# A change to a kernel

A Trainium2 kernel in Tile for eight cores. Each change is traced through the code before it is run; then its result is given, and at the end why.

## The inputs

From the reference program:

~~~python
kernel_name = 'mk_decoder_postln_d1_seqx_r4_aa685f'
~~~

The reference program's inputs, by name, type and shape, before any split over the cores:

~~~text
x: bfloat16 [8, 256, 512]
ctx_2048: bfloat16 [8, 256, 512]
mask_Bx1x2048_fk1: bfloat16 [8, 1, 512]
L0_attn_Wq: bfloat16 [512, 512]
L0_attn_Wk: bfloat16 [512, 512]
L0_attn_Wv: bfloat16 [512, 512]
L0_attn_Wu: bfloat16 [512, 512]
L0_attn_Wo: bfloat16 [512, 512]
L0_xattn_Wq: bfloat16 [256, 256]
L0_xattn_bq: bfloat16 [256]
L0_xattn_Wk: bfloat16 [256, 256]
L0_xattn_bk: bfloat16 [256]
L0_xattn_Wv: bfloat16 [256, 256]
L0_xattn_bv: bfloat16 [256]
L0_ffn_router_weight: bfloat16 [16, 512]
L0_ffn_router_bias: bfloat16 [16]
L0_ffn_gate_up_proj: bfloat16 [16, 512, 1024]
L0_ffn_gate_up_proj_bias: bfloat16 [16, 1024]
L0_ffn_down_proj: bfloat16 [16, 512, 512]
L0_ffn_down_proj_bias: bfloat16 [16, 512]
~~~

## The kernel

This version passes the check below. Lines that stand in the diff are not repeated here, as marked.

~~~python
# ... lines 1 to 7 stand in the diff
AX = mybir.AxisListType
GROUPS = [list(range(8))]
def input_shard_spec():
    a = ("core_a", "core_b", "hbm")
    return {
# ... lines 13 to 22 stand in the diff
    blk = (p[:, None] // 32 == p[None, :] // 32) / 32.0
    o = np.arange(128)
    seln = []
    for b in range(2):
        head = 4 * b + p // 32
# ... lines 28 to 34 stand in the diff
    table = nc.inline_tensor(const_table(), name="ctab")
    V, A, G, T, S = nc.vector, nc.scalar, nc.gpsimd, nc.tensor, nc.sync
    with tc.sbuf_pool(name="w", bufs=1) as W:
        def tile(shape, dt=BF, name=None):
# ... lines 39 to 50 stand in the diff
            return t
        wk = load_w(S, "L0_attn_Wk")
# ... lines 53 to 59 stand in the diff
        for n in ("k", "q", "v"):
            xw[n] = tile([128, 2, 256], name="xw" + n)
            S.dma_start(out=xw[n][:], in_=ins["L0_xattn_W" + n][:, :].rearrange("(i p) c -> p i c", p=128))
        wo = load_w(S, "L0_attn_Wo")
        brow = tile([1, 3, 256], name="brow")
        for i, n in enumerate(("q", "k", "v")):
            G.dma_start(out=brow[:, i, :], in_=ins["L0_xattn_b" + n][:].unsqueeze(0))
        smp = tile([128, 4], name="smp")
        G.dma_start(out=smp[:], in_=ins["mask_Bx1x2048_fk1"][0, 0, :].rearrange("(c p) -> p c", p=128))
        tmb = tile([128, 512], name="tmb")
        G.dma_start(out=tmb[:], in_=ins["mask_Bx1x2048_fk1"][0, 0, :].partition_broadcast(128))
        rw = tile([16, 512], name="rw")
# ... lines 72 to 92 stand in the diff
        wvt = tile([128, 2, 256], name="wvt")
        vaug = tile([128, 4, 16, 32], name="vaug")
        V.memset(vaug[:], 0.0)
        baug = tile([1, 2, 16, 32], name="baug")
        G.memset(baug[:], 0.0)
        def layernorm(pool, src, out, tag):
            st = pool.tile([128, 6], F32, name="st" + tag)
# ... lines 100 to 109 stand in the diff
        qsb = tile([128, 4, 512], name="qsb")
        with tc.sbuf_pool(name="pa", bufs=1) as PA, tc.psum_pool(name="psa", bufs=1) as PS:
            def tr(name):
                return PS.tile([128, 1024], BF, name=name, tag="tr", bufs=2)
            def mm(name):
                return PS.tile([128, 512], F32, name=name, tag="mm", bufs=6)
            pw = mm("pwarm")
            for i in range(9):
                T.matmul(pw[:], lhsT=warm[:, :128], rhs=warm[:], start=True, stop=True)
            xT = PA.tile([128, 4, 256], BF, name="xT")
            for a in range(2):
                p = tr("pxT")
                for k in range(4):
                    T.transpose(p[:, k * 128:(k + 1) * 128], xs[:, a, k::4], ident)
                V.tensor_copy(xT[:, :, a * 128:(a + 1) * 128], p[:, :512].rearrange("p (k t) -> p k t", k=4))
            kk = PA.tile([128, 2, 512], BF, name="kk")
            vv = PA.tile([128, 2, 512], BF, name="vv")
            su = PA.tile([128, 2, 512], F32, name="su")
            qT = PA.tile([128, 4, 256], BF, name="qT")
            def proj(w, a):
                p = mm("pproj")
                for k in range(4):
                    T.matmul(p[:], lhsT=xT[:, k, a * 128:(a + 1) * 128], rhs=w[:, k, :], start=(k == 0), stop=(k == 3))
                return p
            for a in range(2):
                p = proj(wk, a)
                V.tensor_scalar(kk[:, a], p[:], 0.0, None, ALU.max)
            for a in range(2):
                p = proj(wv, a)
                A.activation(vv[:, a], p[:], ACT.Copy)
            for a in range(2):
                p = proj(wu, a)
                A.activation(su[:, a], p[:], ACT.Silu)
            for mp in range(2):
                p = mm("pq")
                for mi in range(2):
                    m = 2 * mp + mi
                    for k in range(4):
                        T.matmul(p[:, mi * 256:(mi + 1) * 256], lhsT=wq[:, k, m * 128:(m + 1) * 128], rhs=xT[:, k, :], start=(k == 0), stop=(k == 3))
                qv = p[:].rearrange("p (m t) -> p m t", m=2)
                if mp == 0:
                    V.tensor_scalar(qT[:, 0:2], qv, 0.0, None, ALU.max)
                else:
                    A.activation(qT[:, 2:4], qv, ACT.Relu)
            pk = mm("pkv")
            for m in range(4):
                for a in range(2):
                    T.matmul(pk[:, m * 128:(m + 1) * 128], lhsT=kk[:, a, m * 128:(m + 1) * 128], rhs=vv[:, a, m * 128:(m + 1) * 128], start=(a == 0), stop=(a == 1))
            kvb = PA.tile([128, 4, 128], BF, name="kvb")
            V.tensor_tensor(kvb[:], pk[:].rearrange("p (m n) -> p m n", m=4), blk.unsqueeze(1).to_broadcast([128, 4, 128]), ALU.mult)
            for n in ("k", "q", "v"):
                p = tr("pw")
                for a in range(2):
                    for i in range(2):
                        T.transpose(p[:, (a * 2 + i) * 128:(a * 2 + i + 1) * 128], xw[n][:, i, a * 128:(a + 1) * 128], ident)
                if n == "v":
                    A.activation(wvt[:], p[:, :512].rearrange("p (a o) -> p a o", a=2), ACT.Copy)
                else:
                    A.activation(waug[n][:, :, :, :16], p[:, :512].rearrange("p (a h d) -> p a h d", a=2, h=16), ACT.Copy, scale=(0.25 if n == "q" else 1.0))
            V.tensor_scalar(baug[:, 0, :, :16], brow[:, 0, :].rearrange("p (h d) -> p h d", h=16), 0.25, None, ALU.mult)
            V.tensor_copy(baug[:, 1, :, :16], brow[:, 1, :].rearrange("p (h d) -> p h d", h=16))
            pb = mm("pb")
            for i in range(2):
                for g in range(4):
                    T.matmul(pb[:, i * 4 + g:i * 4 + g + 1], lhsT=baug[:, i, 4 * g:4 * g + 4, :].rearrange("p h d -> p (h d)"), rhs=ones[:, 0:1], start=True, stop=True)
            bqk = tile([128, 8], F32, name="bqk")
            V.tensor_copy(bqk[:], pb[:, :8])
            for g in range(4):
                p = mm("pkg")
                for a in range(2):
                    T.matmul(p[:], lhsT=waug["k"][:, a, 4 * g:4 * g + 4, :].rearrange("p h d -> p (h d)"), rhs=cx[:, a, :], start=(a == 0), stop=(a == 1))
                V.tensor_scalar(ksb[:, g], p[:], bqk[:, 4 + g:5 + g], None, ALU.add)
            smf = tile([128, 4], F32, name="smf")
            V.tensor_copy(smf[:], smp[:])
            for c in range(4):
                p = mm("pv")
                for a in range(2):
                    T.matmul(p[:, :256], lhsT=cx[:, a, c * 128:(c + 1) * 128], rhs=wvt[:, a, :], start=(a == 0), stop=False)
                T.matmul(p[:, :256], lhsT=ones[:, :128], rhs=brow[:, 2, :], start=False, stop=True)
                V.tensor_scalar(vaug[:, c, :, :16], p[:, :256].rearrange("p (h d) -> p h d", h=16), smf[:, c:c + 1], None, ALU.mult)
                V.tensor_copy(vaug[:, c, :, 16:17], smp[:, c:c + 1].unsqueeze(1).to_broadcast([128, 16, 1]))
            y = PA.tile([128, 2, 512], BF, name="y")
            yT = PA.tile([128, 4, 256], BF, name="yT")
            ms = PA.tile([128, 2, 16], F32, name="ms")
            rn = PA.tile([128, 2, 16], F32, name="rn")
            yu = PA.tile([128, 2, 512], BF, name="yu")
            for a in range(2):
                p = mm("po")
                for m in range(4):
                    T.matmul(p[:, m * 128:(m + 1) * 128], lhsT=qT[:, m, a * 128:(a + 1) * 128], rhs=kvb[:, m, :], start=True, stop=True)
                sq = PA.tile([128, 512], F32, name="sq", bufs=2)
                A.activation(sq[:], p[:], ACT.Square)
                V.tensor_tensor(yu[:, a], p[:], su[:, a], ALU.mult)
                V.tensor_reduce(ms[:, a], sq[:].rearrange("p (h d) -> p h d", h=16), AX.X, ALU.add)
                V.tensor_scalar(ms[:, a], ms[:, a], 1.0 / 32, 1e-24, ALU.mult, ALU.max)
                nr = PA.tile([128, 16], F32, name="nr", bufs=2)
                A.activation(nr[:], ms[:, a], ACT.Sqrt)
                V.reciprocal(rn[:, a], nr[:])
                V.tensor_tensor(y[:, a].rearrange("p (h d) -> p h d", h=16), yu[:, a].rearrange("p (h d) -> p h d", h=16), rn[:, a].unsqueeze(2).to_broadcast([128, 16, 32]), ALU.mult)
                pt = tr("pyT")
                for k in range(4):
                    T.transpose(pt[:, k * 128:(k + 1) * 128], y[:, a, k::4], ident)
                A.activation(yT[:, :, a * 128:(a + 1) * 128], pt[:, :512].rearrange("p (k t) -> p k t", k=4), ACT.Copy)
            for a in range(2):
                p = mm("pz")
                for k in range(4):
                    T.matmul(p[:], lhsT=yT[:, k, a * 128:(a + 1) * 128], rhs=wo[:, k, :], start=(k == 0), stop=(k == 3))
                xr = PA.tile([128, 512], F32, name="xr", bufs=2)
                V.tensor_tensor(xr[:], p[:], xs[:, a], ALU.add)
                layernorm(PA, xr[:], x1b[:, a], "a%d" % a)
            for g in range(4):
                p = mm("pqg")
                for a in range(2):
                    T.matmul(p[:], lhsT=waug["q"][:, a, 4 * g:4 * g + 4, :].rearrange("p h d -> p (h d)"), rhs=x1b[:, a, :], start=(a == 0), stop=(a == 1))
                V.tensor_scalar(qsb[:, g], p[:], bqk[:, g:g + 1], None, ALU.add)
        x2b = tile([128, 2, 512], name="x2b")
        osb = tile([128, 4, 512], name="osb")
        with tc.sbuf_pool(name="pb", bufs=1) as PB, tc.psum_pool(name="psb", bufs=1, reuse_waits="tile") as PS:
            def finish(o):
                on_act = o == 1
                pd = PS.tile([128, 4, 8], F32, name="pd", tag="po", bufs=2)
                for c in range(4):
                    for b in range(2):
                        T.matmul(pd[:, c, 4 * b:4 * b + 4], lhsT=osb[:, 2 * o + b, c * 128:(c + 1) * 128], rhs=e4, start=True, stop=True)
                de = PB.tile([128, 4, 8], F32, name="de", bufs=2)
                V.tensor_scalar(de[:], pd[:], 1e-30, None, ALU.max)
                rd = PB.tile([128, 4, 8], F32, name="rd", bufs=2)
                V.reciprocal(rd[:], de[:])
                rw_ = PB.tile([128, 4, 8, 16], BF, name="rw_", bufs=2)
                V.tensor_copy(rw_[:], rd[:].unsqueeze(3).to_broadcast([128, 4, 8, 16]))
                pn = PS.tile([128, 512], F32, name="pn", tag="po", bufs=2)
                for b in range(2):
                    T.matmul(pn[:], lhsT=seln[b], rhs=osb[:, 2 * o + b], start=(b == 0), stop=(b == 1))
                ns = PB.tile([128, 512], F32, name="ns", bufs=2)
                if on_act:
                    A.activation(ns[:], pn[:], ACT.Copy)
                else:
                    V.tensor_copy(ns[:], pn[:])
                pr = PS.tile([128, 512], F32, name="prd", tag="po", bufs=2)
                for c in range(4):
                    T.matmul(pr[:, c * 128:(c + 1) * 128], lhsT=rw_[:, c].rearrange("p h d -> p (h d)"), rhs=ident, start=True, stop=True)
                at = PB.tile([128, 512], F32, name="at", bufs=2)
                V.tensor_tensor(at[:], pr[:], ns[:], ALU.mult)
                V.tensor_tensor(at[:], at[:], x1b[:, o], ALU.add)
                layernorm(PB, at[:], x2b[:, o], "b%d" % o)
            units = [(g, c, j) for g in range(4) for c in range(4) for j in range(4)]
            po = {}
            for i in range(0, 64, 3):
                us = units[i:i + 3]
                pe = PS.tile([128, 3, 512], F32, name="pe", bufs=2)
                for n, (g, c, j) in enumerate(us):
                    r = slice(32 * j, 32 * j + 32)
                    T.matmul(pe[:, n], lhsT=ksb[r, g, c * 128:(c + 1) * 128], rhs=qsb[r, g, :], start=True, stop=True)
                ex = PB.tile([128, 3, 512], BF, name="ex", bufs=4)
                A.activation(ex[:, :len(us)], pe[:, :len(us)], ACT.Exp)
                for n, (g, c, j) in enumerate(us):
                    r = slice(32 * j, 32 * j + 32)
                    if c == 0 and j == 0:
                        po[g] = PS.tile([128, 512], F32, name="po", tag="po", bufs=2)
                    T.matmul(po[g][r, :], lhsT=vaug[:, c, 4 * g + j, :], rhs=ex[:, n], start=(c == 0), stop=(c == 3))
                    if c == 3 and j == 3:
# ... lines 271 to 281 stand in the diff
            for k in range(4):
                T.transpose(pr[:, k * 16:(k + 1) * 16], rw[:, k::4], ident[:16, :16])
            V.tensor_copy(rwT[:], pr[:].rearrange("p (k e) -> p k e", k=4))
            for a in range(2):
# ... lines 286 to 385 stand in the diff
~~~

## The check

Each version is built for the chip and then run in the instruction-level simulator with its race detector on. The run must end, and the outputs must be finite and agree with the reference within bounds. A version can fail by a data race, a semaphore race, a deadlock, NaN or inf, wrong values, a read of memory that it has not written, or a refusal by the build. The simulator fills memory that was never written with NaN and refuses most reads of bytes that still belong to an earlier tile. Tile gives a tile its slot at its first write; tiles of one tag take their slots in the order in which the code first writes them, while other ready work may be reordered; a deadlock over slots is found when the kernel is built.

## Change 1, to the kernel above

~~~diff
--- before.py
+++ after.py
@@ -1,7 +1,11 @@
 import numpy as np
 import ml_dtypes
+import concourse.bass as bass
 from concourse import mybir
+from concourse.libnrt import PhysicalAddress, get_dma_mask_from_physical
+from concourse.replica_groups import logical_to_physical_core_id
 BF = mybir.dt.bfloat16
+I32 = mybir.dt.int32
 F32 = mybir.dt.float32
 ACT = mybir.ActivationFunctionType
 ALU = mybir.AluOpType
@@ -13,10 +17,18 @@
         "x": (a, None, None),
         "ctx_2048": (a, None, None),
         "mask_Bx1x2048_fk1": (a, None, None),
-        "L0_ffn_gate_up_proj": (a, None, None),
-        "L0_ffn_gate_up_proj_bias": (a, None),
-        "L0_ffn_down_proj": (a, None, None),
+        "L0_ffn_gate_up_proj": ("hbm", None, None),
+        "L0_ffn_gate_up_proj_bias": ("hbm", None),
+        "L0_ffn_down_proj": ("hbm", None, None),
     }
+def routes(arm, r):
+    base = arm.logical - arm.logical % 8
+    src = arm.pa.phys
+    dst = logical_to_physical_core_id(base + r, arm.node_id_4)
+    pa = PhysicalAddress.from_phys(dst, node_id=arm.node_id_4)
+    there = get_dma_mask_from_physical(src, dst)
+    back = get_dma_mask_from_physical(dst, src)
+    return dict(pid=pa.pnc, routing_id=pa.rid, dma_engine_mask=there), bin(back).count("1")
 def const_table():
     p = np.arange(128)
     ident = np.eye(128)
@@ -28,7 +40,11 @@
         d = p % 32
         seln.append(((o[None, :] == (head * 16 + d)[:, None]) & (d < 16)[:, None]) * 1.0)
     e4 = (p[:, None] == 32 * np.arange(4)[None, :] + 16) * 1.0
-    return np.concatenate([ident, blk, *seln, e4], axis=1).astype(ml_dtypes.bfloat16)
+    um = (p[:, None] < p[None, :]) * 1.0 - 1.0
+    iota = np.broadcast_to(p[None, :], (128, 128))
+    tb = np.tile(np.arange(4), 8)
+    vals = np.stack([np.broadcast_to(p[:, None], (128, 32)), np.broadcast_to(tb[None, :] + 1, (128, 32)), np.zeros((128, 32))], axis=2)
+    return np.concatenate([ident, blk, *seln, e4, um, iota, vals.reshape(128, 96)], axis=1).astype(ml_dtypes.bfloat16)
 def kernel(tc, ins, outs):
     nc = tc.nc
     pid = nc.vector.partition_id()
@@ -39,12 +55,14 @@
             return W.tile(shape, dt, name=name)
         xs = tile([128, 2, 512], name="xs")
         S.dma_start(out=xs[:], in_=ins["x"][0].rearrange("(a p) f -> p a f", p=128))
-        ct = tile([128, 516], name="ct")
+        ct = tile([128, 868], name="ct")
         A.dma_start(out=ct[:, 0:128], in_=table[:, 0:128])
         ident = ct[:, 0:128]
         blk = ct[:, 128:256]
         seln = [ct[:, 256:384], ct[:, 384:512]]
         e4 = ct[:, 512:516]
+        um = ct[:, 516:644]
+        iota = ct[:, 644:772]
         def load_w(eng, key):
             t = tile([128, 4, 512], name=key)
             eng.dma_start(out=t[:], in_=ins[key][:, :].rearrange("(p k) n -> p k n", k=4))
@@ -53,7 +71,7 @@
         wv = load_w(A, "L0_attn_Wv")
         wu = load_w(S, "L0_attn_Wu")
         wq = load_w(A, "L0_attn_Wq")
-        S.dma_start(out=ct[:, 128:516], in_=table[:, 128:516])
+        S.dma_start(out=ct[:, 128:868], in_=table[:, 128:868])
         cx = tile([128, 2, 512], name="cx")
         S.dma_start(out=cx[:], in_=ins["ctx_2048"][0].rearrange("(a p) f -> p a f", p=128))
         xw = {}
@@ -72,21 +90,21 @@
         G.dma_start(out=rw[:], in_=ins["L0_ffn_router_weight"][:, :])
         rb = tile([1, 16], name="rb")
         G.dma_start(out=rb[:], in_=ins["L0_ffn_router_bias"][:].unsqueeze(0))
-        gub = tile([128, 2, 4, 2], name="gub")
-        G.dma_start(out=gub[:], in_=ins["L0_ffn_gate_up_proj_bias"][:, :].rearrange("e (p m t) -> p e m t", m=4, t=2))
+        gub = tile([8, 1024], name="gub")
+        G.dma_start(out=gub[:], in_=ins["L0_ffn_gate_up_proj_bias"][:, :])
         db = tile([16, 512], name="db")
         G.dma_start(out=db[:], in_=ins["L0_ffn_down_proj_bias"][:, :])
-        wgu = tile([128, 2, 4, 1024], name="wgu")
-        wdn = tile([128, 2, 4, 512], name="wdn")
-        for e in range(2):
+        wgu = tile([128, 8, 4, 1024], name="wgu")
+        wdn = tile([128, 8, 4, 512], name="wdn")
+        for e in range(8):
             S.dma_start(out=wgu[:, e], in_=ins["L0_ffn_gate_up_proj"][e].rearrange("(p k) n -> p k n", k=4))
             S.dma_start(out=wdn[:, e], in_=ins["L0_ffn_down_proj"][e].rearrange("(p k) n -> p k n", k=4))
         warm = tile([128, 512], name="warm")
         V.memset(warm[:], 0.0)
         ones = tile([1, 512], name="ones")
         G.memset(ones[:], 1.0)
-        eps = tile([128, 1], F32, name="eps")
-        G.memset(eps[:], 1e-5)
+        mhalf = tile([128, 1], F32, name="mhalf")
+        G.memset(mhalf[:], -0.5)
         waug = {n: tile([128, 2, 16, 32], name="waug" + n) for n in ("q", "k")}
         for n in ("q", "k"):
             V.memset(waug[n][:], 0.0)
@@ -100,10 +118,9 @@
             V.bn_stats(st[:], src)
             mv = pool.tile([128, 2], F32, name="mv" + tag)
             V.bn_aggr(mv[:], st[:])
-            ve = pool.tile([128, 1], F32, name="ve" + tag)
-            A.activation(ve[:], mv[:, 1:2], ACT.Sqrt, bias=eps[:])
             rs = pool.tile([128, 1], F32, name="rs" + tag)
-            V.reciprocal(rs[:], ve[:])
+            G.tensor_scalar(rs[:], mv[:, 1:2], 1e-5, None, ALU.add)
+            G.tensor_tensor(rs[:], rs[:], mhalf[:], ALU.pow)
             V.tensor_scalar(out, src, mv[:, 0:1], rs[:], ALU.subtract, ALU.mult)
         x1b = tile([128, 2, 512], name="x1b")
         ksb = tile([128, 4, 512], name="ksb")
@@ -271,11 +288,44 @@
                         V.tensor_tensor(osb[:, g], po[g][:], tmb[:], ALU.mult)
                         if g % 2 == 1:
                             finish(g // 2)
-        xall = tile([128, 8, 1024], name="xall")
-        sall = tile([128, 8, 32], F32, name="sall")
+        NT, NTM = 11, 20
+        xd = nc.dram_tensor("xd", [512, 512], BF)
+        zd = nc.dram_tensor("zd", [1280, 512], BF)
+        zero = tile([128, 1, 512], name="zero")
+        G.memset(zero[:], 0.0)
+        S.dma_start(out=zd[:, :].rearrange("(p a) f -> p a f", p=128), in_=zero[:].to_broadcast([128, 10, 512]))
+        onesq = tile([128, 128], name="onesq")
+        G.memset(onesq[:], 1.0)
+        one32 = tile([128, 32], F32, name="one32")
+        G.memset(one32[:], 1.0)
+        lgx = tile([128, 2, 20], F32, name="lgx")
+        G.memset(lgx[:], -3e38)
+        t8 = tile([128, 2, 8], F32, name="t8")
+        inc_ = tile([128, 33], F32, name="inc_")
+        G.memset(inc_[:], 0.0)
+        be = tile([128, 9], F32, name="be")
+        G.memset(be[:], 0.0)
+        vals = ct[:, 772:868].rearrange("p (i v) -> p i v", v=3)
+        pf = tile([128, 1], F32, name="pf")
+        V.tensor_copy(pf[:], vals[:, 0, 0:1])
+        hoff = tile([128, 1], F32, name="hoff")
+        V.tensor_scalar(hoff[:], pf[:], 64.0, 640.0, ALU.is_ge, ALU.mult)
+        V.tensor_scalar(hoff[:], hoff[:], -128.0, None, ALU.add)
+        dump = tile([128, 1], F32, name="dump")
+        V.tensor_scalar(dump[:], pf[:], 640.0, None, ALU.add)
+        iota64 = tile([128, 2 * NTM], F32, name="iota64")
+        V.tensor_scalar(iota64[:], iota[:, :2 * NTM], 64.0, None, ALU.mult)
+        gv = gub[:].rearrange("e (n t) -> e n t", t=2)
+        V.tensor_scalar(gv[:, :, 1], gv[:, :, 1], 1.0, None, ALU.add)
+        dbs = tile([16, 512], name="dbs")
+        V.tensor_scalar(dbs[:], db[:], 1.702, None, ALU.mult)
         xT2 = tile([128, 4, 256], name="xT2")
         sc = tile([128, 2, 16], F32, name="sc")
+        sp = tile([128, 2, 16], F32, name="sp")
         scT = tile([16, 256], name="scT")
+        mysc = tile([128, 8, 4], F32, name="mysc")
+        half = (pid & 1) * 8
+        S.dma_start(out=xd[0:256, :].rearrange("(a p) f -> p a f", p=128), in_=x2b[:])
         with tc.sbuf_pool(name="pc", bufs=1) as PC, tc.psum_pool(name="psc", bufs=1) as PS:
             rwT = PC.tile([128, 4, 16], BF, name="rwT")
             pr = PS.tile([128, 64], BF, name="pr")
@@ -286,100 +336,228 @@
                 p = PS.tile([128, 512], BF, name="pxT2", bufs=2)
                 for k in range(4):
                     T.transpose(p[:, k * 128:(k + 1) * 128], x2b[:, a, k::4], ident)
-                V.tensor_copy(xT2[:, :, a * 128:(a + 1) * 128], p[:].rearrange("p (k t) -> p k t", k=4))
-            with tc.collective(replica_groups=GROUPS, shared_outs=[xall[:]], sems=1) as cc:
-                (r,) = cc.sems
-                inc = cc.remote_dma_broadcast_einops(xall[:], xT2[:].rearrange("p k t -> p (k t)"), remote_sem=r, repeat="R p f -> S p R f")
-                cc.wait_inc(r, inc, acquire=[xall[:]])
-            for a in range(2):
-                pl = PS.tile([128, 16], F32, name="pl", bufs=2)
+                if a == 0:
+                    V.tensor_copy(xT2[:, :, a * 128:(a + 1) * 128], p[:].rearrange("p (k t) -> p k t", k=4))
+                else:
+                    A.activation(xT2[:, :, a * 128:(a + 1) * 128], p[:].rearrange("p (k t) -> p k t", k=4), ACT.Copy)
+            pl = PS.tile([128, 2, 16], F32, name="pl")
+            for a in range(2):
+                T.matmul(pl[:, a], lhsT=ones[:, :128], rhs=rb[:], start=True, stop=False)
                 for k in range(4):
-                    T.matmul(pl[:], lhsT=xT2[:, k, a * 128:(a + 1) * 128], rhs=rwT[:, k, :], start=(k == 0), stop=False)
-                T.matmul(pl[:], lhsT=ones[:, :128], rhs=rb[:], start=False, stop=True)
-                lg = PC.tile([128, 16], F32, name="lg", bufs=2)
-                V.tensor_copy(lg[:], pl[:])
-                t8 = PC.tile([128, 8], F32, name="t8", bufs=2)
-                V.max(t8[:], lg[:])
-                nm = PC.tile([128, 1], F32, name="nm", bufs=2)
-                V.tensor_scalar(nm[:], t8[:, 0:1], -1.0, None, ALU.mult)
-                ee = PC.tile([128, 16], F32, name="ee", bufs=2)
-                A.activation(ee[:], lg[:], ACT.Exp, bias=nm[:])
-                em = PC.tile([128, 16], F32, name="em", bufs=2)
-                sm = PC.tile([128, 1], F32, name="sm", bufs=2)
-                V.scalar_tensor_tensor(em[:], lg[:], t8[:, 3:4], ee[:], ALU.is_ge, ALU.mult, accum_out=sm[:])
-                rs = PC.tile([128, 1], F32, name="rsm", bufs=2)
-                V.reciprocal(rs[:], sm[:])
-                V.tensor_scalar(sc[:, a], em[:], rs[:], None, ALU.mult)
-                scb = PC.tile([128, 16], BF, name="scb", bufs=2)
-                V.tensor_copy(scb[:], sc[:, a])
-                ps = PS.tile([16, 128], BF, name="ps", bufs=1)
-                T.transpose(ps[:], scb[:], ident)
-                V.tensor_copy(scT[:, a * 128:(a + 1) * 128], ps[:])
-            with tc.collective(replica_groups=GROUPS, shared_outs=[sall[:]], sems=1) as cc:
-                (r,) = cc.sems
-                inc = cc.remote_dma_broadcast_einops(sall[:], sc[:].rearrange("p a e -> p (a e)"), remote_sem=r, repeat="R p f -> S p R f")
-                cc.wait_inc(r, inc, acquire=[sall[:]])
-        z = tile([128, 8, 2, 512], name="z")
-        mysc = tile([128, 16, 2], F32, name="mysc")
-        V.tensor_copy(mysc[:], sall[:].rearrange("p r (a e) -> p (r a) e", a=2)[:, :, bass_ds(pid * 2, 2)])
-        gl = tile([128, 2, 4, 2], F32, name="gl")
-        V.tensor_copy(gl[:], gub[:])
-        lim = tile([128, 2, 4], F32, name="lim")
-        lim2 = tile([128, 2, 4], F32, name="lim2")
-        up1 = tile([128, 2, 4], F32, name="up1")
-        V.tensor_scalar(lim[:], gl[:, :, :, 1], -1.0, 7.0, ALU.mult, ALU.add)
-        V.tensor_scalar(lim2[:], gl[:, :, :, 1], -1.0, -7.0, ALU.mult, ALU.add)
-        V.tensor_scalar(up1[:], gl[:, :, :, 1], 1.0, None, ALU.add)
+                    T.matmul(pl[:, a], lhsT=xT2[:, k, a * 128:(a + 1) * 128], rhs=rwT[:, k, :], start=False, stop=(k == 3))
+            V.tensor_copy(lgx[:, :, :16], pl[:])
+            for a in range(2):
+                V.max(t8[:, a], lgx[:, a, :16])
+            nm = PC.tile([128, 2], F32, name="nm")
+            V.tensor_scalar(nm[:], t8[:, :, 0], -1.0, None, ALU.mult)
+            V.memset(t8[:, :, 4:8], -3e38)
+            ee = PC.tile([128, 2, 16], F32, name="ee")
+            mr = PC.tile([128, 2, 20], F32, name="mr")
+            em = PC.tile([128, 2, 16], F32, name="em")
+            sm = PC.tile([128, 2], F32, name="sm")
+            for a in range(2):
+                A.activation(ee[:, a], lgx[:, a, :16], ACT.Exp, bias=nm[:, a:a + 1])
+                V.match_replace(mr[:, a], t8[:, a], lgx[:, a], 3e38)
+            for a in range(2):
+                V.scalar_tensor_tensor(em[:, a], mr[:, a, :16], 1e38, ee[:, a], ALU.is_ge, ALU.mult, accum_out=sm[:, a:a + 1])
+            rs = PC.tile([128, 2], F32, name="rsm")
+            V.reciprocal(rs[:], sm[:])
+            V.tensor_tensor(sc[:], em[:], rs[:].unsqueeze(2).to_broadcast([128, 2, 16]), ALU.mult)
+            scb_ = tile([128, 2, 16], name="scb")
+            G.tensor_copy(scb_[:], sc[:])
+            V.tensor_copy(mysc[:, :, 0:2].rearrange("p e t -> p t e"), sc[:, :, bass.ds(half, 8)])
+            dead = PC.tile([128, 1], F32, name="dead")
+            A.activation(dead[:], ee[:, 0, 0:1], ACT.Silu)
+            with tc.collective(replica_groups=GROUPS, shared_outs=[xd[:, :], sp[:]], sems=3) as cc:
+                sx, ss, sq_ = cc.sems
+                passed = cc.remote_sem_update_broadcast(sq_).ins
+                for arm in tc.SwitchCoreId([mybir.EngineType.Pool]):
+                    rt, n = routes(arm, (arm.logical % 8) ^ 1)
+                    cc.remote_dma(xd[256:512, :].rearrange("(a p) f -> p a f", p=128), x2b[:], remote_sem=sx, **rt)
+                    cc.remote_dma(sp[:].rearrange("p a e -> p (a e)"), sc[:].rearrange("p a e -> p (a e)"), remote_sem=ss, **rt)
+                    cc.wait_inc(ss, n, acquire=[sp[:]])
+                    cc.wait_inc(sx, n, acquire=[xd[:, :]])
+                cc.wait_inc(sq_, passed.remote_sem_inc(), acquire=[xd[:, :]])
+        mk = tile([128, 32], name="mk")
+        off = tile([128, 32], F32, name="off")
+        base = tile([128, 8, 4], F32, name="base")
+        rf = tile([128, 32], F32, name="rf")
+        cb = tile([128, 32], name="cb")
+        cnt = tile([128, 8], F32, name="cnt")
+        cni = tile([128, 8], I32, name="cni")
+        posi = tile([128, 32], I32, name="posi")
+        ri = tile([128, 32], I32, name="ri")
+        ci = tile([128, 32], I32, name="ci")
+        cr = tile([128, 8], F32, name="cr")
+        off8 = tile([128, 8], F32, name="off8")
+        cmp = tile([128, 2 * NTM, 8], F32, name="cmp")
+        evf = tile([128, 2 * NTM], F32, name="evf")
+        oh = tile([8, 2 * NTM], name="oh")
+        bq = tile([128, 2 * NTM, 2, 4], F32, name="bq")
+        ctl = tile([1, 2 * NTM], I32, name="ctl")
+        ctn = tile([1, 1], I32, name="ctn")
+        hot = tile([128, 32, 128], name="hot")
+        rhs = tile([128, 32, 3, NT], name="rhs")
+        cho = tile([128, 32, NT], name="cho")
+        idg = tile([128, NTM], I32, name="idg")
+        ids = tile([128, NTM], I32, name="ids")
+        ssc = tile([128, NTM], F32, name="ssc")
+        with tc.psum_pool(name="psl", bufs=1) as PS:
+            V.tensor_copy(mysc[:, :, 2:4].rearrange("p e t -> p t e"), sp[:, :, bass.ds(half, 8)])
+            ms_ = mysc[:].rearrange("p e t -> p (e t)")
+            V.tensor_scalar(mk[:], ms_, 0.0, None, ALU.is_gt)
+            pt = PS.tile([128, 32], F32, name="ptot")
+            T.matmul(pt[:], lhsT=onesq[:], rhs=mk[:], start=True, stop=True)
+            pp = PS.tile([128, 32], F32, name="ppre")
+            T.matmul(pp[:], lhsT=um, rhs=mk[:], start=True, stop=True)
+            V.tensor_copy(vals[:, :, 2], ms_)
+            V.tensor_scalar(off[:], mk[:], 8192.0, -8192.0, ALU.mult, ALU.add)
+            V.tensor_tensor_scan(inc_[:, 1:33], one32[:], pt[:], 0.0, ALU.mult, ALU.add)
+            V.tensor_tensor(cnt[:], inc_[:, 4::4], inc_[:, 0:32:4], ALU.subtract)
+            V.tensor_scalar(cni[:], cnt[:], 63.0, None, ALU.add)
+            V.tensor_scalar(cni[:], cni[:], 4032, None, ALU.bitwise_and)
+            V.tensor_copy(cr[:], cni[:])
+            V.tensor_tensor_scan(be[:, 1:9], one32[:, :8], cr[:], 0.0, ALU.mult, ALU.add)
+            V.tensor_tensor(off8[:], be[:, 0:8], inc_[:, 0:32:4], ALU.subtract)
+            V.tensor_tensor(base[:], inc_[:, 1:33].rearrange("p (e t) -> p e t", t=4), off8[:].unsqueeze(2).to_broadcast([128, 8, 4]), ALU.add)
+            V.tensor_tensor(off[:], off[:], base[:].rearrange("p e t -> p (e t)"), ALU.add)
+            V.tensor_tensor(posi[:], pp[:], off[:], ALU.add)
+            V.tensor_scalar(ri[:], posi[:], 127, None, ALU.bitwise_and)
+            V.tensor_copy(rf[:], ri[:])
+            V.tensor_scalar(ci[:], posi[:], 7, None, ALU.arith_shift_right)
+            V.tensor_copy(cb[:], ci[:])
+            def lists(c0, n):
+                V.tensor_tensor(cho[:, :, :n], iota[:, c0:c0 + n].unsqueeze(1).to_broadcast([128, 32, n]), cb[:].unsqueeze(2).to_broadcast([128, 32, n]), ALU.is_equal)
+                V.tensor_tensor(rhs[:, :, :, :n], cho[:, :, :n].unsqueeze(2).to_broadcast([128, 32, 3, n]), vals.unsqueeze(3).to_broadcast([128, 32, 3, n]), ALU.mult)
+            def lists2(PS, PB, c0, n):
+                pl = PS.tile([128, 3, n], F32, name="plist")
+                for i in range(32):
+                    T.matmul(pl[:], lhsT=hot[:, i, :], rhs=rhs[:, i, :, :n], start=(i == 0), stop=(i == 31))
+                ls = PB.tile([128, 3, NT], F32, name="ls")
+                V.tensor_copy(ls[:, :, :n], pl[:])
+                t = PB.tile([128, NT], F32, name="lt")
+                V.scalar_tensor_tensor(t[:, :n], ls[:, 1, :n], 128.0, ls[:, 0, :n], ALU.mult, ALU.add)
+                V.tensor_scalar(idg[:, c0:c0 + n], t[:, :n], -128.0, 0.0, ALU.add, ALU.max)
+                e = PB.tile([128, NT], F32, name="le")
+                V.tensor_scalar(e[:, :n], ls[:, 1, :n], 0.0, dump[:], ALU.is_equal, ALU.mult)
+                V.scalar_tensor_tensor(ids[:, c0:c0 + n], t[:, :n], hoff[:], e[:, :n], ALU.add, ALU.add)
+                V.tensor_copy(ssc[:, c0:c0 + n], ls[:, 2, :n])
+            lists(0, NT)
+            for i in range(32):
+                V.tensor_scalar(hot[:, i, :], iota, rf[:, i:i + 1], None, ALU.is_equal)
+            V.tensor_tensor(cmp[:], iota64[:].unsqueeze(2).to_broadcast([128, 2 * NTM, 8]), be[:, 1:9].unsqueeze(1).to_broadcast([128, 2 * NTM, 8]), ALU.is_ge)
+            V.tensor_reduce(evf[:], cmp[:], AX.X, ALU.add)
+            V.tensor_scalar(evf[:], evf[:], 7.0, None, ALU.min)
+            V.tensor_copy(ctl[:], evf[0:1, :])
+            V.tensor_copy(ctn[:], be[0:1, 8:9])
+            V.tensor_scalar(oh[:], evf[0:8, :], pf[0:8, :], None, ALU.is_equal)
+            lists2(PS, W, 0, NT)
+            pbq = PS.tile([128, 2, 4, 2 * NTM], F32, name="pbq")
+            gvm = gub[:].rearrange("e (d m t) -> e m t d", m=4, t=2)
+            for t in range(2):
+                for m in range(4):
+                    T.matmul(pbq[:, t, m, :], lhsT=gvm[:, m, t, :], rhs=oh[:], start=True, stop=True)
+            V.tensor_copy(bq[:].rearrange("p b t m -> p t m b"), pbq[:])
+        why = "a count of passed experts, held to 7, and eight lists over 512 tokens with four experts each take at most 2552 slots"
+        PEE = [mybir.EngineType.PE]
+        nslot = nc.values_load(ctn[0:1, 0:1], min_val=0, max_val=2560, skip_runtime_bounds_check_because=why)
+        wgv = wgu[:].rearrange("p e k (d m t) -> p e k m t d", m=4, t=2)
+        def gather(PD, col, bufs):
+            xg = PD.tile([128, 512], BF, name="xg", bufs=bufs)
+            G.indirect_dma_start(out=xg[:], out_offset=None, in_=xd[:, :], in_offset=bass.IndirectOffsetOnAxis(ap=col, axis=0))
+            return xg
+        def block(PD, PS, xg, ev, scol, bcol, wcol, nb):
+            px = PS.tile([128, 4, 128], BF, name="px", bufs=nb)
+            for k in range(4):
+                T.transpose(px[:, k, :], xg[:, k::4], ident)
+            xx = PD.tile([128, 4, 128], BF, name="xx", bufs=nb)
+            V.tensor_copy(xx[:], px[:])
+            p = PS.tile([128, 2, 2, 4, 64], F32, name="pgu", bufs=nb)
+            for t in range(2):
+                for h in range(2):
+                    for m in range(4):
+                        for k in range(4):
+                            T.matmul(p[:, t, h, m, :], lhsT=wgv[:, bass.ds(ev[h], 1), k, m, t, :].rearrange("p a d -> p (a d)"), rhs=xx[:, k, 64 * h:64 * h + 64], start=(k == 0), stop=(k == 3))
+            gg = PD.tile([128, 2, 4, 64], BF, name="gg", bufs=2)
+            V.tensor_tensor(gg[:], p[:, 0], bcol(0).unsqueeze(3).to_broadcast([128, 2, 4, 64]), ALU.add)
+            V.tensor_scalar(gg[:], gg[:], 7.0, None, ALU.min)
+            sg = PD.tile([128, 2, 4, 64], BF, name="sg", bufs=2)
+            A.activation(sg[:], gg[:], ACT.Silu, scale=1.702)
+            uu = PD.tile([128, 2, 4, 64], BF, name="uu", bufs=2)
+            V.tensor_tensor(uu[:], p[:, 1], bcol(1).unsqueeze(3).to_broadcast([128, 2, 4, 64]), ALU.add)
+            V.tensor_scalar(uu[:], uu[:], -6.0, 8.0, ALU.max, ALU.min)
+            ac = PD.tile([128, 2, 4, 64], BF, name="ac", bufs=2)
+            V.tensor_tensor(ac[:], uu[:], sg[:], ALU.mult)
+            pd = PS.tile([128, 4, 2, 64], F32, name="pdn", bufs=1)
+            for h in range(2):
+                for n in range(4):
+                    for m in range(4):
+                        T.matmul(pd[:, n, h, :], lhsT=wdn[:, bass.ds(ev[h], 1), m, n * 128:(n + 1) * 128].rearrange("p a d -> p (a d)"), rhs=ac[:, h, m, :], start=(m == 0), stop=(m == 3))
+            yt = PD.tile([128, 4, 128], BF, name="yt", bufs=2)
+            A.activation(yt[:], pd[:].rearrange("p n h s -> p n (h s)"), ACT.Copy)
+            py = PS.tile([128, 512], BF, name="py", bufs=1)
+            for n in range(4):
+                T.transpose(py[:, n * 128:(n + 1) * 128], yt[:, n, :], ident)
+            yy = PD.tile([128, 512], BF, name="yy", bufs=2 * nb)
+            A.activation(yy[:], py[:], ACT.Copy, scale=wcol)
+            G.indirect_dma_start(out=zd[:, :], out_offset=bass.IndirectOffsetOnAxis(ap=scol, axis=0), in_=yy[:], in_offset=None, compute_op=ALU.add)
         with tc.sbuf_pool(name="pd", bufs=1) as PD, tc.psum_pool(name="psd", bufs=1) as PS:
-            for e in range(2):
-                wv_ = wgu[:, e].rearrange("p k (d m t) -> p k m t d", m=4, t=2)
-                for r in range(8):
-                    xx = xall[:, r].rearrange("p (k t) -> p k t", k=4)
-                    ac = PD.tile([128, 4, 256], BF, name="ac", bufs=3)
-                    for m in range(4):
-                        p = PS.tile([128, 2, 256], F32, name="pgu", bufs=4)
-                        for t in range(2):
-                            for k in range(4):
-                                T.matmul(p[:, t], lhsT=wv_[:, k, m, t, :], rhs=xx[:, k, :], start=(k == 0), stop=(k == 3))
-                        gg = PD.tile([128, 256], F32, name="gg", bufs=3)
-                        V.tensor_scalar(gg[:], p[:, 0], gl[:, e, m, 0:1], 7.0, ALU.add, ALU.min)
-                        sg = PD.tile([128, 256], BF, name="sg", bufs=3)
-                        A.activation(sg[:], gg[:], ACT.Silu, scale=1.702)
-                        uu = PD.tile([128, 256], F32, name="uu", bufs=3)
-                        V.tensor_scalar(uu[:], p[:, 1], lim[:, e, m:m + 1], lim2[:, e, m:m + 1], ALU.min, ALU.max)
-                        V.scalar_tensor_tensor(ac[:, m], uu[:], up1[:, e, m:m + 1], sg[:], ALU.add, ALU.mult)
-                    for a in range(2):
-                        p = PS.tile([128, 512], F32, name="pdn", bufs=2)
-                        for m in range(4):
-                            T.matmul(p[:], lhsT=ac[:, m, a * 128:(a + 1) * 128], rhs=wdn[:, e, m, :], start=(m == 0), stop=(m == 3))
-                        if e == 0:
-                            A.activation(z[:, r, a], p[:], ACT.Copy, scale=mysc[:, 2 * r + a, 0:1])
-                        else:
-                            V.scalar_tensor_tensor(z[:, r, a], p[:], mysc[:, 2 * r + a, 1:2], z[:, r, a], ALU.mult, ALU.add)
-        zr = tile([128, 8, 1024], name="zr")
-        with tc.collective(replica_groups=GROUPS, shared_outs=[zr[:]], sems=1) as cc:
-            (r,) = cc.sems
-            inc = cc.remote_dma_broadcast_einops(zr[:], z[:].rearrange("p r a f -> p r (a f)"), remote_sem=r, rearrange="R P S F -> S P R F")
-            cc.wait_inc(r, inc, acquire=[zr[:]])
-        yo = tile([128, 2, 512], name="yo")
+            AHEAD = 5
+            xgs = [gather(PD, idg[:, i:i + 1], AHEAD + 1) for i in range(AHEAD)]
+            for i in range(NT):
+                if i + AHEAD < NT:
+                    xgs.append(gather(PD, idg[:, i + AHEAD:i + AHEAD + 1], AHEAD + 1))
+                ev = [nc.values_load(ctl[0:1, 2 * i + h:2 * i + h + 1], engines=PEE, min_val=0, max_val=7, skip_runtime_bounds_check_because=why) for h in range(2)]
+                block(PD, PS, xgs[i], ev, ids[:, i:i + 1], lambda t: bq[:, 2 * i:2 * i + 2, t, :], ssc[:, i:i + 1], 2)
+        with tc.If(nslot > 128 * NT):
+            with tc.sbuf_pool(name="pe", bufs=1) as PD, tc.psum_pool(name="pse", bufs=1) as PS:
+                lists(NT, NTM - NT)
+                lists2(PS, PD, NT, NTM - NT)
+                ntile = (nslot + 127) // 128
+                with tc.For_i(NT, ntile) as b:
+                    cur = PD.tile([128, 1], I32, name="curg")
+                    V.tensor_copy(cur[:], idg[:, bass.ds(b, 1)])
+                    cus = PD.tile([128, 1], I32, name="curs")
+                    V.tensor_copy(cus[:], ids[:, bass.ds(b, 1)])
+                    cuw = PD.tile([128, 1], F32, name="curw")
+                    V.tensor_copy(cuw[:], ssc[:, bass.ds(b, 1)])
+                    cub = PD.tile([128, 2, 2, 4], F32, name="curb")
+                    V.tensor_copy(cub[:], bq[:, bass.ds(b * 2, 2), :, :])
+                    cue = PD.tile([1, 2], I32, name="cure")
+                    V.tensor_copy(cue[:], ctl[0:1, bass.ds(b * 2, 2)])
+                    ev = [nc.values_load(cue[0:1, h:h + 1], engines=PEE, min_val=0, max_val=7, skip_runtime_bounds_check_because=why) for h in range(2)]
+                    block(PD, PS, gather(PD, cur[:], 1), ev, cus[:], lambda t: cub[:, :, t, :], cuw[:], 1)
+        zo = tile([128, 2, 2, 512], name="zo")
+        zp = tile([128, 2, 2, 512], name="zp")
+        zv = zd[:, :].rearrange("(h q) f -> q h f", h=2)
+        S.dma_start(out=zo[:], in_=zv[0:256].rearrange("(a p) h f -> p a h f", p=128))
+        with tc.collective(replica_groups=GROUPS, shared_outs=[zp[:]], sems=2) as cc:
+            sz, sq_ = cc.sems
+            passed = cc.remote_sem_update_broadcast(sq_).ins
+            for arm in tc.SwitchCoreId([mybir.EngineType.Pool]):
+                rt, n = routes(arm, (arm.logical % 8) ^ 1)
+                cc.remote_dma(zp[:].rearrange("p a h f -> p (a h f)"), zv[256:512].rearrange("(a p) h f -> p a h f", p=128), remote_sem=sz, **rt)
+                cc.wait_inc(sz, n, acquire=[zp[:]])
+            cc.wait_inc(sq_, passed.remote_sem_inc(), acquire=[zp[:]])
+        yo = [tile([128, 512], name="yo%d" % a) for a in range(2)]
+        yall = [tile([128, 8, 512], name="yall%d" % a) for a in range(2)]
         with tc.sbuf_pool(name="pf", bufs=1) as PF, tc.psum_pool(name="psf", bufs=1) as PS:
+            scr = PS.tile([16, 2, 128], BF, name="ps", bufs=1)
+            for a in range(2):
+                T.transpose(scr[:, a], scb_[:, a], ident)
+            V.tensor_copy(scT[:].rearrange("e (a t) -> e a t", a=2), scr[:])
             for a in range(2):
                 p = PS.tile([128, 512], F32, name="pf", bufs=2)
-                T.matmul(p[:], lhsT=scT[:, a * 128:(a + 1) * 128], rhs=db[:], start=True, stop=True)
-                b = PF.tile([128, 512], F32, name="pre", bufs=2)
-                V.tensor_tensor(b[:], p[:], x2b[:, a], ALU.add)
-                p2 = PS.tile([128, 512], F32, name="pf2", bufs=2)
-                for r in range(8):
-                    T.matmul(p2[:], lhsT=ident, rhs=zr[:, r, a * 512:(a + 1) * 512], start=(r == 0), stop=(r == 7))
+                T.matmul(p[:], lhsT=scT[:, a * 128:(a + 1) * 128], rhs=dbs[:], start=True, stop=False)
+                for i, z in enumerate((zo, zp)):
+                    for h in range(2):
+                        T.matmul(p[:], lhsT=ident, rhs=z[:, a, h, :], start=False, stop=(i == 1 and h == 1))
                 c = PF.tile([128, 512], F32, name="fin", bufs=2)
-                V.scalar_tensor_tensor(c[:], p2[:], 1.0 / 1.702, b[:], ALU.mult, ALU.add)
-                layernorm(PF, c[:], yo[:, a], "f%d" % a)
-        yall = tile([128, 8, 1024], name="yall")
-        with tc.collective(replica_groups=GROUPS, shared_outs=[yall[:]], sems=1) as cc:
-            (r,) = cc.sems
-            inc = cc.remote_dma_broadcast_einops(yall[:], yo[:].rearrange("p a f -> p (a f)"), remote_sem=r, repeat="R p f -> S p R f")
-            cc.wait_inc(r, inc, acquire=[yall[:]])
-        S.dma_start(out=outs[0].rearrange("r (a p) f -> p r a f", p=128), in_=yall[:].rearrange("p r (a f) -> p r a f", a=2))
-def bass_ds(start, size):
-    import concourse.bass as bass
-    return bass.ds(start, size)
+                V.scalar_tensor_tensor(c[:], p[:], 1.0 / 1.702, x2b[:, a], ALU.mult, ALU.add)
+                layernorm(PF, c[:], yo[a][:], "f%d" % a)
+        with tc.collective(replica_groups=GROUPS, shared_outs=[yall[0][:], yall[1][:]], sems=2) as cc:
+            incs = [cc.remote_dma_broadcast_einops(yall[a][:], yo[a][:], remote_sem=cc.sems[a], repeat="R p f -> S p R f") for a in range(2)]
+            for a in range(2):
+                cc.wait_inc(cc.sems[a], incs[a], acquire=[yall[a][:]])
+        for a in range(2):
+            S.dma_start(out=outs[0].rearrange("r (a p) f -> p a r f", p=128)[:, a], in_=yall[a][:])
~~~

### Trace

1. Hunks in order.
- Imports, `I32`; FFN weights sharded on `"hbm"`; new `routes`.
- `const_table` grows from 516 to 868 columns (`um`, `iota`, `vals`); `ct` and its second DMA follow.
- `gub` becomes `[8, 1024]`; `wgu`/`wdn` hold 8 experts; `eps` gives way to `mhalf`.
- `layernorm` computes the root on GpSimd with `ALU.pow`.
- New DRAM `xd`, `zd`; router batched over `a`; pair exchange with sems `sx`, `ss`, `sq_`.
- Slot lists in pool "psl"; gather, expert block and accumulating scatter in "psd"; rare overflow under `tc.If` in "pse".
- Second pair exchange into `zp`; final sum in "psf"; `yall` split in two with one sem each.

2. Table columns: 128+128+256+4 = 516, `um` to 644, `iota` to 772, `vals` to 868. The slices match, and the integers (at most 127) are exact in bf16. `vals` column 2 holds zeros until `V.tensor_copy(vals[:, :, 2], ms_)` writes the scores. Closed.

3. `layernorm`: `rs` = (var + 1e-5) ** -0.5, all SBUF operands, fp32. GpSimd may not touch PSUM, and `mv`, `mhalf` and `rs` are SBUF tiles. `mhalf` is memset before use.

4. Router. `pl` is one bank holding two groups. Can the `start=True` for `a=1`, which needs only `ones` and `rb`, run before group 0 ends? The Trainium skill's PSUM page says a `first_mm` clears the bits of the whole bank, so that order would lose group 0's bias. Tile, however, gives two TensorE instructions on one bank of a tensor their queue order, so group 0 ends first. Its data stay after the second clear.

5. Top four. `t8[:, :, 4:8]` is set to -3e38 and `lgx[:, :, 16:20]` holds four such values, so the four spare matches land in the padding. Exactly four logits become 3e38, and `is_ge 1e38` selects them. `nm` reads column 0, untouched by the memset. `accum_out` is fp32.

6. First exchange. Each core writes its own `xd[0:256]`; the peer (`^ 1`) writes rows 256..511 and `sp`. Every gatherable row 0..511 is written before `acquire=[xd[:, :]]` lets the gather start. `sx`, `ss` and `sq_` each have one kind of increment, so data from one transfer cannot satisfy another wait. `n` counts engines in the reverse mask, which is the sender's mask as seen from the receiver. All eight cores also wait on `sq_`. Source and destination shapes are `[128, 2, 512]` and `[128, 32]`.

7. Slot arithmetic. `um[p,i]` is -1 for p >= i, so `pp` is minus the count of selected tokens at or after i. Adding inclusive `inc_` gives the start plus the count before i; `off8` shifts each expert to its 64-rounded start. The slices `4::4` and `0:32:4` of 33 columns give 8 each. `cni` is (cnt+63) & 4032, valid for at most 512. Unselected entries are at most -8192+2552, so `ci` is negative and never equals `iota`. The total is at most 2552, under 20*128.

8. Lists. `t` = 128*(tb+1)+p, so `idg` = t-128, or 0 for an empty slot: in 0..511. `ids` for a filled slot is the token, plus 640 for partitions 64 and above. An empty slot gives 512+p (512..575), or 512+p+640 (1216..1279). All stay inside 1280.
Can two rows repeat in one scatter? One half of 64 slots belongs to one expert, hence distinct tokens; the halves go to separate 640-row regions; dump rows are distinct. The DMA page requires unique indices for accumulation, and this holds.

9. Order of scatters. Each names all of `zd[:, :]`, as the zero fill does, so access-based dependencies serialise them, including the later reads by `zo` and the exchange. The DMA page warns that a queue alone does not order these; the safety therefore rests on Tile's tracking of `zd`.

10. Expert block. `wgv[:, ds, k, m, t, :]` with `xx[:, k, 64h:64h+64]` contracts f = 4p+k, matching `(p k) n`. Activation row 4d+m matches `wdn`. Up bias has 1 added, and clipping at -6 and 8 equals clip at ±7 plus 1. Silu with 1.702 gives a factor undone by `1.0 / 1.702`; `dbs` carries the same factor. Empty slots use row 0 and weight 0, so they add zero.

11. PSUM in "psd": `pgu` is 4096 B, two banks, twice = 4; `px` 2; `pdn` 1; `py` 1: eight exactly. Each `t` fills one bank, so no matmul crosses. "psl": `ptot`, `ppre`, `plist`, `pbq` (1280 B) = 4. "pse": `px` 1, `pgu` 2, `pdn`, `py`, `plist` = 6. Groups inside a bank run one after another.

12. Tile slots: `xg` has 6 buffers. At i=0 gather 5 takes the sixth; at i=1 gather 6 reuses slot 0, read by block 0 earlier in the code. At i=5 gather 10 is the last (5+5 < 11). Nothing waits on later work.

13. SBUF bytes per partition in W.
- Through `db`: `xs` 2048, `ct` 1736, five weights 20480, `cx` 2048, `xw` 3072, `brow` 1536, small inputs 5160: 36080.
- `wgu`+`wdn` 98304: 134384. `warm`, `ones`, `mhalf`, `waug`, `wvt`, `vaug`, `baug`: 147700 after 13316.
- `x1b`, `ksb`, `qsb`, `bqk`, `smf`, `x2b`, `osb`: 16432, giving 164132.
- Router tiles 6004: 170136; list tiles about 15456: 185592.
- `zo`, `zp` 8192: 193784; `yo` 2048 and `yall` 16384: 212216.
Padding of small tiles to 32 bytes adds about 420, near 212640. The limit of about 208 KiB is about 212,800.
Inner pools: "pa" about 28 KiB, met while W holds about 158 KB; "pd" is 22528, with 185592 = 208120; "pf" (about 4.2 KB) closes before `yall` is first written. Since a tile gets its slot at its first write, every moment fits, though narrowly at the end. Were W reserved whole, the sum would not fit; the slot rule speaks against that.

14. Second exchange. Destination `zp` is flattened to `[128, 2048]`, source is `[128, 2, 2, 512]`: equal elements in equal order. Does the builder demand equal shapes? The Trainium skill does not say. The rest matches: rows 256..511 of each half are the peer's tokens, and `zo` takes rows 0..255.

15. Final part. `scT` from `scb_`, `dbs` K=16, then four identity matmuls into one group; `stop` only on the last. Each `yall[a]` has its own sem, and the output DMA follows its acquire. `bass_ds` has no remaining user.

16. Overflow branch. `lists(11, 9)` rebuilds `rhs` over `iota[11:20]`; `hot` is still held; `curg`, `curs` and the others are written before reads. The loop runs b from 11 to at most 19.

17. Weighing: no fault follows from the printed lines. The riskiest new access is the accumulating scatter into `zd`, closed by unique `ids` and by whole-tensor dependencies. The residual doubts are build matters: the tight SBUF total and the differing shapes of the `zp` transfer. The forecast is that the version passes.

Verdict before the run: it passes the check (chance of passing: 66 in 100).

### Result

The version was refused by the build.

~~~text
ValueError: Not enough space for pool "pa" with 27.5625 kb per partition, max_allocated=0 in MemoryType.SB. There was 0.21875 kb per partition left
Pool allocated at kernel.py:148
~~~

## Trying a fix

The build places pool "pa" (27.5625 KiB, 28224 bytes) and finds 0.21875 KiB (224 bytes) left. W is opened first and keeps one slot per tile name for the whole kernel, late tiles included: `wgu` and `wdn` for eight experts (98304 bytes), `hot`, `rhs`, `zo`, `zp`, `yall`. Step 13 counts W near 212640 bytes but rejects the reading that W is reserved whole; the message shows that reading holds. The enlarged `wgu` and `wdn` and the new list and exchange tiles set it off. A repair must cut at least 28000 bytes from W. Late local tiles can take the slots of tiles whose last use is earlier in the code, by a shared tag. Destinations written by other cores, `sp`, `zp` and `yall`, keep slots of their own.

~~~diff
--- before.py
+++ after.py
@@ -52,6 +52,6 @@
     V, A, G, T, S = nc.vector, nc.scalar, nc.gpsimd, nc.tensor, nc.sync
     with tc.sbuf_pool(name="w", bufs=1) as W:
-        def tile(shape, dt=BF, name=None):
-            return W.tile(shape, dt, name=name)
+        def tile(shape, dt=BF, name=None, tag=None):
+            return W.tile(shape, dt, name=name, tag=tag or name)
         xs = tile([128, 2, 512], name="xs")
         S.dma_start(out=xs[:], in_=ins["x"][0].rearrange("(a p) f -> p a f", p=128))
@@ -124,6 +124,6 @@
             V.tensor_scalar(out, src, mv[:, 0:1], rs[:], ALU.subtract, ALU.mult)
         x1b = tile([128, 2, 512], name="x1b")
-        ksb = tile([128, 4, 512], name="ksb")
-        qsb = tile([128, 4, 512], name="qsb")
+        ksb = tile([128, 4, 512], name="ksb", tag="L0_attn_Wu")
+        qsb = tile([128, 4, 512], name="qsb", tag="L0_attn_Wv")
         with tc.sbuf_pool(name="pa", bufs=1) as PA, tc.psum_pool(name="psa", bufs=1) as PS:
             def tr(name):
@@ -240,6 +240,6 @@
                     T.matmul(p[:], lhsT=waug["q"][:, a, 4 * g:4 * g + 4, :].rearrange("p h d -> p (h d)"), rhs=x1b[:, a, :], start=(a == 0), stop=(a == 1))
                 V.tensor_scalar(qsb[:, g], p[:], bqk[:, g:g + 1], None, ALU.add)
-        x2b = tile([128, 2, 512], name="x2b")
-        osb = tile([128, 4, 512], name="osb")
+        x2b = tile([128, 2, 512], name="x2b", tag="waugq")
+        osb = tile([128, 4, 512], name="osb", tag="L0_attn_Wk")
         with tc.sbuf_pool(name="pb", bufs=1) as PB, tc.psum_pool(name="psb", bufs=1, reuse_waits="tile") as PS:
             def finish(o):
@@ -292,5 +292,5 @@
         xd = nc.dram_tensor("xd", [512, 512], BF)
         zd = nc.dram_tensor("zd", [1280, 512], BF)
-        zero = tile([128, 1, 512], name="zero")
+        zero = tile([128, 1, 512], name="zero", tag="xwv")
         G.memset(zero[:], 0.0)
         S.dma_start(out=zd[:, :].rearrange("(p a) f -> p a f", p=128), in_=zero[:].to_broadcast([128, 10, 512]))
@@ -320,5 +320,5 @@
         dbs = tile([16, 512], name="dbs")
         V.tensor_scalar(dbs[:], db[:], 1.702, None, ALU.mult)
-        xT2 = tile([128, 4, 256], name="xT2")
+        xT2 = tile([128, 4, 256], name="xT2", tag="waugk")
         sc = tile([128, 2, 16], F32, name="sc")
         sp = tile([128, 2, 16], F32, name="sp")
@@ -391,5 +391,5 @@
         cr = tile([128, 8], F32, name="cr")
         off8 = tile([128, 8], F32, name="off8")
-        cmp = tile([128, 2 * NTM, 8], F32, name="cmp")
+        cmp = tile([128, 2 * NTM, 8], F32, name="cmp", tag="cx")
         evf = tile([128, 2 * NTM], F32, name="evf")
         oh = tile([8, 2 * NTM], name="oh")
@@ -397,6 +397,6 @@
         ctl = tile([1, 2 * NTM], I32, name="ctl")
         ctn = tile([1, 1], I32, name="ctn")
-        hot = tile([128, 32, 128], name="hot")
-        rhs = tile([128, 32, 3, NT], name="rhs")
+        hot = tile([128, 32, 128], name="hot", tag="L0_attn_Wo")
+        rhs = tile([128, 32, 3, NT], name="rhs", tag="vaug")
         cho = tile([128, 32, NT], name="cho")
         idg = tile([128, NTM], I32, name="idg")
@@ -528,5 +528,5 @@
                     ev = [nc.values_load(cue[0:1, h:h + 1], engines=PEE, min_val=0, max_val=7, skip_runtime_bounds_check_because=why) for h in range(2)]
                     block(PD, PS, gather(PD, cur[:], 1), ev, cus[:], lambda t: cub[:, :, t, :], cuw[:], 1)
-        zo = tile([128, 2, 2, 512], name="zo")
+        zo = tile([128, 2, 2, 512], name="zo", tag="L0_attn_Wq")
         zp = tile([128, 2, 2, 512], name="zp")
         zv = zd[:, :].rearrange("(h q) f -> q h f", h=2)
@@ -540,5 +540,5 @@
                 cc.wait_inc(sz, n, acquire=[zp[:]])
             cc.wait_inc(sq_, passed.remote_sem_inc(), acquire=[zp[:]])
-        yo = [tile([128, 512], name="yo%d" % a) for a in range(2)]
+        yo = [tile([128, 512], name="yo%d" % a, tag="xw" + "kq"[a]) for a in range(2)]
         yall = [tile([128, 8, 512], name="yall%d" % a) for a in range(2)]
         with tc.sbuf_pool(name="pf", bufs=1) as PF, tc.psum_pool(name="psf", bufs=1) as PS:
~~~

The shared tags save 4096 bytes each for `ksb`, `qsb`, `osb`, `zo` and, after the slot grows to 8192, `hot`; the others save 10560. The total is 31040 against 28000, leaving about 3 KiB. Pools "pb" and "pd" need less than "pa". Each second tenant is first written after the first one's last use in the code, so no slot deadlock is expected. A fault hidden behind the build refusal, in the exchanges or the scatter, remains the main risk. Chance of passing: 62 in 100.

The patched version was refused by the build.

~~~text
ValueError: Unable to balance aps with more than 3 dims for APs zo_4768 and zd with shapes [128, 4, 1, 512] and [128, 2, 2, 512]; aps [[2048, 128], [512, 4], [1, 1], [1, 512]] and [[512, 128], [65536, 2], [327680, 2], [1, 512]]
Generated at kernel.py:533
ant_traceback:   File "test.py", line 546, in test_kernel
_ret = kernel(tc, ins, outs)
File "kernel.py", line 533, in kernel
S.dma_start(out=zo[:], in_=zv[0:256].rearrange("(a p) h f -> p a h f", p=128))
[cut]
~~~

### A second try, on top of the first

The first fault is gone: pool "pa" is no longer refused, and a second fault that it hid now shows. The printed part of the message, which is cut, names the load of `zo`. Its DRAM side steps 512 over 128 partitions, 65536 over 2 for `a`, 327680 over 2 for `h`, and 1 over 512. No two of these merge, because a half of `zd` is 640 rows, not 256. That makes four dims where the builder balances three. The change's view `zv` set it off, and the transfer into `zp` reads rows 256 to 511 through the same four-dim pattern. A repair must move one `a` at a time, leaving p, h and f on both sides. The two sends to `zp` each get their own semaphore, so each wait counts one transfer, as `sx` and `ss` do.

~~~diff
--- before.py
+++ after.py
@@ -531,12 +531,15 @@
         zp = tile([128, 2, 2, 512], name="zp")
         zv = zd[:, :].rearrange("(h q) f -> q h f", h=2)
-        S.dma_start(out=zo[:], in_=zv[0:256].rearrange("(a p) h f -> p a h f", p=128))
-        with tc.collective(replica_groups=GROUPS, shared_outs=[zp[:]], sems=2) as cc:
-            sz, sq_ = cc.sems
+        for a in range(2):
+            S.dma_start(out=zo[:, a], in_=zv[a * 128:(a + 1) * 128])
+        with tc.collective(replica_groups=GROUPS, shared_outs=[zp[:]], sems=3) as cc:
+            sz0, sz1, sq_ = cc.sems
             passed = cc.remote_sem_update_broadcast(sq_).ins
             for arm in tc.SwitchCoreId([mybir.EngineType.Pool]):
                 rt, n = routes(arm, (arm.logical % 8) ^ 1)
-                cc.remote_dma(zp[:].rearrange("p a h f -> p (a h f)"), zv[256:512].rearrange("(a p) h f -> p a h f", p=128), remote_sem=sz, **rt)
-                cc.wait_inc(sz, n, acquire=[zp[:]])
+                cc.remote_dma(zp[:, 0], zv[256:384], remote_sem=sz0, **rt)
+                cc.remote_dma(zp[:, 1], zv[384:512], remote_sem=sz1, **rt)
+                cc.wait_inc(sz0, n, acquire=[zp[:]])
+                cc.wait_inc(sz1, n, acquire=[zp[:]])
             cc.wait_inc(sq_, passed.remote_sem_inc(), acquire=[zp[:]])
         yo = [tile([128, 512], name="yo%d" % a, tag="xw" + "kq"[a]) for a in range(2)]
~~~

Every transfer out of `zv` now has the dims 128, 2 and 512 on both sides, so the balancing closes, and rows 256 to 383 and 384 to 511 still land in `a` 0 and 1. The collective holds three semaphores, as the first exchange does. New risk is small: two sends and two waits on one buffer. The larger risk is that the simulator has not yet run the exchanges, the reused slots or the accumulating scatter. Chance of passing: 62 in 100.

The patched version passed the check.

The patched version was not run on a chip. The pass confirms that the pools fit and the three-dim transfers build, and it cures both faults. Nothing of the change is lost; reused slots add waits. No run tested any tag alone. Three claims of the tries were false. "A repair must cut at least 28000 bytes from `W`": what must shrink is the sum of `W` and "pa", so smaller tiles in "pa" could have given part of it. "because a half of `zd` is 640 rows, not 256": in the order p, a, h, 256 rows would not merge either. "must move one `a` at a time": one `h` serves too.

## Why change 1 failed

An open pool takes room for all its slots over its whole life, late ones included; the first message shows this rule, and the shared tags, which only reduce the slots of `W`, bear it out. Before the change the whole of `W` came to about 159,000 bytes, which left room for "pa".

The second rule is also the builder's. A `dma_start` may have at most three dims on a side after merging, and neighbouring dims with counts above 1 merge only if the outer step equals the inner step times its count. The old loads and sends met it.

On a chip. The build refuses this version, so no program exists and nothing reaches a chip.

The trace in hindsight. Step 13 went wrong. It formed nearly the right total, 212,640 against the roughly 212,600 implied by the message, and wrote "Were W reserved whole, the sum would not fit; the slot rule speaks against that." The rule that a tile gets its slot at its first write governs slots inside a pool; it was taken, without checking, to let other pools use space that "w" would need later.

The printed nesting shows the danger: `W` stays open to the end and "pa" opens inside it. Adding 28,224 for "pa" to the whole of `W` gives about 240,800, above about 212,800. Step 17 then counted this as a "tight SBUF total" when it was the decisive excess, and its "no fault follows from the printed lines" was false: both refusals follow from printed lines.

Step 14 looked at the transfer into `zp`, not at the refused load of `zo`, and with the wrong question. It compared element counts and shapes for `zp`, but did not count the dims of the `zv` side, nor those of the load of `zo`, which reads through the same view. The pass of the patched version shows no further fault in the exchanges, the lists or the scatter as they ran; it does not tell whether the overflow branch under `tc.If` was taken.

To carry over. When a change enlarges a long-lived Tile pool, add up all the slots that pool ever takes, those of each tag once and at the size of its largest tile, including those first written late, and add, for each moment, the pools open inside it. Late first writes lower nothing; sharing a slot by tag, or moving tiles to a pool opened later or closed earlier, does. For each DMA through a rearranged view, write out steps and counts on both sides, merge what merges, and count the dims left.
